# A change to a kernel

A Trainium2 kernel in raw Bass. Each change is traced through the code before it is run; then its result is given, and at the end why.

## The inputs

The reference program's inputs, by name, type and shape:

~~~text
L0_attn_x: float32 [8, 512, 128]
L0_attn_Wq: float32 [128, 128]
L0_attn_bq: float32 [128]
L0_attn_Wk: float32 [128, 128]
L0_attn_bk: float32 [128]
L0_attn_Wv: float32 [128, 128]
L0_attn_bv: float32 [128]
L0_attn_Wo: float32 [128, 128]
L0_attn_bo: float32 [128]
L0_ffn_W1: float32 [8, 128, 512]
L0_ffn_b1: float32 [8, 512]
L0_ffn_W2: float32 [8, 512, 128]
L0_ffn_b2: float32 [8, 128]
L0_ffn_Wr: float32 [128, 8]
L0_ffn_br: float32 [8]
L1_attn_Wq: float32 [128, 128]
L1_attn_Wk: float32 [128, 128]
L1_attn_Wv: float32 [128, 128]
L1_attn_Wo: float32 [128, 128]
L1_ffn_router_w: float32 [16, 128]
L1_ffn_router_b: float32 [16]
L1_ffn_w1: float32 [16, 128, 512]
L1_ffn_b1: float32 [16, 512]
L1_ffn_w2: float32 [16, 512, 128]
L1_ffn_b2: float32 [16, 128]
~~~

## The kernel

This version passes the check below. Parts that the changes do not touch are left out, as marked.

~~~python
from contextlib import ExitStack
import concourse.bass as bass
import numpy as np
from concourse import mybir
ALU = mybir.AluOpType
ACT = mybir.ActivationFunctionType
F32 = mybir.dt.float32
BF16 = mybir.dt.bfloat16
I32 = mybir.dt.int32
U32 = mybir.dt.uint32
AX_X = mybir.AxisListType.X
P = 128
D = 128
BATCHES, SEQ = 8, 512
TOKENS = BATCHES * SEQ
NT = TOKENS // P
GT = SEQ // P
NG = NT // GT
HEADS = 16
HD = D // HEADS
DFF = 512
FC = DFF // P
LN_EPS = 1e-5
CAPACITY = -(-5 * TOKENS * 2 // (4 * 16))
E0, S0 = 8, 2
E1, S1 = 16, CAPACITY // P
# ... lines 27 to 30 left out
REGION = TOKENS + S0 * P
SPARE = MOE[0]["tiles"] * S0 * P - PAIRS
ROW = D + 1
TAG = 65536.0
NEG = -3.0e38
WROW = FC * P + FC * D + FC + D
FFN0, ATTN, FFN1, LINATTN = range(4)
SUBLAYERS = [FFN0, ATTN, FFN0, FFN1, LINATTN, FFN1]
# ... lines 39 to 48 left out
V_RING = 3
# ... lines 50 to 53 left out
PAIR = 2
def constant_layout():
    at, out = 0, {}
    for name, n in [("ident", P), ("before", P), ("ones", P), ("tokid", NT), ("eoff", E1),
                    ("region", E1), ("jtab", 16), ("tile", MOE[0]["tiles"]),
# ... lines 59 to 95 left out
    at, out = 0, {}
# ... lines 97 to 100 left out
def build(nc, x_in, cst_in, w_in, ex0_in, ex1_in, out):
# ... lines 102 to 105 left out
    with ctx:
        def sb(name, shape, dt=F32):
            return ctx.enter_context(nc.sbuf_tensor(name, shape, dt))
        def sem(name):
            return ctx.enter_context(nc.semaphore(name))
        X = sb("X", [P, NT, D])
        CST = sb("CST", [P, CN])
        WT = sb("WT", [P, WN])
        BST = sb("BST", [P, NT, 6])
        LN = sb("LN", [P, 12, NT])
        MEAN, RSTD = LN[:, 0, :], LN[:, 1, :]
        YC = sb("YC", [P, 2, 2, GT, D])
        GATE = sb("GATE", [P, 2, NT])
        XS = sb("XS", [P, 2, GT, D])
        XT = sb("XT", [P, 2, SEQ])
        PS = ctx.enter_context(nc.psum_tensor("PS", [P, 8 * 512], F32))
        def bank(n, a=0, b=512):
            return PS[:, 512 * n + a:512 * n + b]
        def cst(name):
            a, n = CL[name]
            return CST[:, a:a + n]
        def wt(name):
            a, n = WL[name]
            return WT[:, a:a + n]
        ident = cst("ident")
# ... lines 131 to 149 left out
        cv = Carver()
        LG = cv([GT, E1])
        RT = [cv([GT, E1]) for _ in range(3)]
        OH = cv([2, GT, E1])
        PL = cv([2, GT, E1])
        MB = cv([2, GT, E1], BF16)
        SUM = cv([2, E1], BF16)
        SUMF = cv([E1])
        R1 = cv([20, NT])
        SLOT = cv([2, NT], U32)
# ... lines 160 to 168 left out
        XRB = cv([2, 2, GT, ROW])
        RKB = cv([2, GT * E0])
        shared = cv.at
        XR = cv([2, NT, ROW])
        WE = cv([RING, WROW])
        XP = cv([RING, S1, ROW])
        XPT = cv([PAIR, S1 * P])
        HT = cv([PAIR, FC, S1 * P])
# ... lines 177 to 182 stand in the diff
        KS = cv([QK_RING, 4, SEQ], BF16)
        QH = cv([HI_RING, 2, SEQ], BF16)
        KH = cv([HI_RING, 2, SEQ], BF16)
        PT = cv([2, 4, GT, SEQ])
        VA = cv([V_RING * GT, HEADS, HD + 1])
# ... lines 188 to 191 left out
        OT = cv([SEQ])
        RD = cv([GT, 4])
        AO = cv([GT, D])
        AT = cv([SEQ])
        QF = cv([2, SEQ])
        QT = cv([2, SEQ])
# ... lines 198 to 203 stand in the diff
        LKM = cv([2, GT, D])
        LKE = cv([2, GT, D])
        LKF = cv([2, GT, D])
        LV = cv([2, GT, D + 1])
        BD = cv([2, D + HEADS])
        LRD = cv([2, GT, HEADS])
        LDN = cv([2, GT, HEADS])
        LAO = cv([2, GT, D])
        LAT = cv([2, SEQ])
        ZERO = sb("ZERO", [P, S0, ROW])
        ones_bf = sb("ones_bf", [P, P], BF16)
        before_bf = sb("before_bf", [P, P], BF16)
        BUFS = [nc.dram_tensor("dispatched0", (E0 * REGION + SPARE, ROW), F32).ap(),
                nc.dram_tensor("dispatched1", (E1 * REGION, ROW), F32).ap()]
# ... lines 218 to 222 left out
        s_dve, s_pool_chain = sem("dve_step"), sem("pool_step")
        s_var, s_sd = sem("variance_ready"), sem("deviation_ready")
        s_xs, s_tr, s_xt = sem("xs_ready"), sem("xs_transposed"), sem("xt_ready")
        s_row = sem("rows_copied")
        s_batch = [sem(f"batch_dispatched{u}") for u in range(2)]
        s_stats, s_rk = sem("batch_stats_ready"), sem("ranks_copied")
        s_lg, s_lgc = sem("logits_done"), sem("logits_copied")
        s_gap, s_ex = sem("score_gap_ready"), sem("gap_exp_ready")
        s_sum = sem("choices_summed")
        s_mask, s_rank = sem("chosen_ready"), sem("ranks_done")
        s_counts, s_tiles, s_tails = sem("counts_done"), sem("tiles_ready"), sem("tails_cleared")
        s_slot, s_disp = sem("slots_ready"), sem("rows_dispatched")
# ... lines 235 to 240 left out
        s_yin = [sem(f"y_gathered{u}") for u in range(2)]
        s_comb = sem("group_combined")
        s_out = sem("out_stored")
        s_proj, s_rope, s_rot = sem("projected"), sem("rope_read"), sem("qk_roped")
        s_hi, s_r1, s_mid, s_lo = sem("hi_part"), sem("rest1"), sem("mid_part"), sem("lo_part")
# ... lines 246 to 261 left out
        s_ap, s_at, s_op, s_od = sem("ao_transposed"), sem("at_copied"), sem("wo_done"), sem("residual_done")
        s_lq, s_lqe, s_lqf = sem("lin_q_done"), sem("lin_q_exp"), sem("lin_q_ready")
        s_lk, s_lke, s_lkf = sem("lin_kv_done"), sem("lin_k_exp"), sem("lin_k_ready")
# ... lines 265 to 270 stand in the diff
        FFNS = [k for k in SUBLAYERS if k in (FFN0, FFN1)]
        def moe_of(f):
            return MOE[0 if FFNS[f] == FFN0 else 1]
        def first_kind(f):
            return sum(k == FFN0 for k in FFNS[:f])
# ... lines 276 to 284 left out
        def hidden_chunk(S, q):
            n = chunks_held(S)
            at = 2048 // n * (q % n)
# ... lines 288 to 297 stand in the diff
            return 0 <= n < NG
        class Chain:
            def __init__(self, eng, s):
                self.eng, self.s, self.n = eng, s, 0
            def __call__(self, ins):
                ins.then_inc(self.s, 1)
                self.n += 1
                self.eng.wait_ge(self.s, self.n)
            def many(self, *all_ins):
                for ins in all_ins:
                    ins.then_inc(self.s, 1)
                self.n += len(all_ins)
                self.eng.wait_ge(self.s, self.n)
        @block.sync
        def _(sp):
# ... lines 313 to 333 left out
            def fetches(L):
                for i in range(1, NG // 2):
                    fetch(L, i, 0)
                    fetch(L, i, 1)
            def moe(L):
# ... lines 339 to 342 left out
                S, tiles, ex = m["S"], m["tiles"], ex_in[SUBLAYERS[L] == FFN1]
                buf = BUFS[0 if S == S0 else 1]
                if S == S0:
                    sp.wait_ge(s_tiles, first_kind(f) + 1)
                    for e in range(E0):
                        end = sp.value_load(CNT[0:1, e:e + 1], min_val=e * REGION, max_val=e * REGION + TOKENS)
# ... lines 349 to 359 stand in the diff
                def load(i, c):
                    tau, r = i * RING + c, c % RING
                    if S == S0:
                        row = sp.value_load(TS[0:1, bass.ds(tau, 1)], min_val=0, max_val=E0 * REGION + SPARE - S0 * P)
                        e = sp.value_load(ET[0:1, bass.ds(tau, 1)], min_val=0, max_val=E0 - 1)
                    else:
                        row, e = tau * REGION, tau
                    if not (isinstance(i, int) and i == 0 and c < RING):
                        sp.wait_ge(s_yc, T0 + tau - (RING - 1))
# ... lines 369 to 380 left out
                for r in range(RING):
                    sp.wait_ge(s_yo[r], scattered0(f + 1, r))
                fetch(L, 0, 0)
# ... lines 384 to 389 stand in the diff
                                 QP[:, :, 0, :]).then_inc(s_qd, 16)
                def store_keys(b, n):
                    sp.dma_start(QKD[b, 1, PARTS * n:PARTS * n + PARTS].rearrange("a r t -> r a t"),
                                 QP[:, n, 1, :].unsqueeze(1).to_broadcast((P, PARTS, SEQ))).then_inc(s_qd, 16)
                def store(b):
                    sp.wait_ge(s_lo, b)
# ... lines 396 to 398 left out
                def store_first():
                    sp.wait_ge(s_lo0, 1)
# ... lines 401 to 425 left out
                for G in range(-EARLY, GROUPS):
                    b, g = G // 4, G % 4
                    if 0 <= G + 3 < GROUPS:
                        if g == 1:
                            sp.wait_ge(s_qd, STORES * (b + 2))
# ... lines 431 to 437 left out
                    elif g == 0 and batch(b + 1):
                        store(b + 1)
            for L, kind in enumerate(SUBLAYERS):
                if kind in (FFN0, FFN1):
# ... lines 442 to 447 stand in the diff
                t0 = i * (2 * GT) + u * GT
                sp.wait_ge(s_comb, i * 2 + (NG * ffn_of(L) + u + 1))
                sp.dma_start(res[:, bass.ds(t0, GT), :], X[:, bass.ds(t0, GT), :]).then_inc(s_out, 16)
# ... lines 451 to 456 left out
            sp.wait_ge(s_out, 16 * NG)
        @block.gpsimd
        def _(pool):
            nc.gpsimd.memset(ZERO[:, :, :], 0.0).then_inc(s_zero, 1)
            chain = Chain(pool, s_pool_chain)
            def moe(L):
                f = ffn_of(L)
                m, T0 = moe_of(f), TILES0[ffn_of(L)]
                S, tiles = m["S"], m["tiles"]
# ... lines 466 to 480 left out
                def scatter(i, c):
# ... lines 482 to 484 left out
                    for s in range(S):
                        pool.indirect_dma_start(YK, bass.IndirectOffsetOnAxis(ap=ID[:, r, s:s + 1], axis=0),
                                                YS[:, r, s, :], None).then_inc(s_yo[r], 16)
                whole = tiles // RING
                for i in range(0, whole):
                    for c in range(RING):
# ... lines 491 to 496 stand in the diff
                    pool.wait_ge(s_st1, b + 1)
                    deviation(cols).then_inc(s_rs1, 1)
                def rotate(b):
# ... lines 500 to 503 left out
                    pool.wait_ge(s_mid, b)
# ... lines 505 to 518 left out
            def deviation(cols):
# ... lines 520 to 543 left out
                    pool.tensor_scalar(rows[:, k, :, D], cst("tokid")[:, cols], TAG * (f + 1) + k * TOKENS, None,
                                       ALU.add).then_inc(s_pool_chain, 1)
# ... lines 546 to 552 left out
            def route_send(L, r):
# ... lines 554 to 563 left out
                more = pool.tensor_tensor(SUM[:, 1 - u, 0:E], SUM[:, u, 0:E], SUMF[:, 0:E], ALU.add)
# ... lines 565 to 569 left out
                chain(pool.tensor_tensor(w, w, cst("region")[:, 0:E].unsqueeze(1).to_broadcast((P, GT, E)), ALU.add))
# ... lines 571 to 576 left out
                pool.tensor_copy(SLOT[:, :, cols], R1[:, 9:11, cols]).then_inc(s_slot, 1)
                pool.wait_ge(s_slot, n)
                pool.wait_ge(s_row, n)
                for j in range(GT):
                    for k in range(2):
                        pool.indirect_dma_start(BUFS[0], bass.IndirectOffsetOnAxis(ap=SLOT[:, k, t0 + j:t0 + j + 1], axis=0),
                                                rows[:, k, j, :], None).then_inc(s_batch[u], 16)
            for L, kind in enumerate(SUBLAYERS):
                if kind in (FFN0, FFN1):
# ... lines 586 to 591 stand in the diff
                if i is None and not fused(L) and not hidden_route(L):
                    act.wait_ge(s_var, dev0(L) + 1)
                    act.activation(LN[:, 7, :], LN[:, 6, :], ACT.Sqrt).then_inc(s_sd, 1)
                elif i is not None and fused(L):
                    act.wait_ge(s_var, i * 2 + (dev0(L) + u + 1))
                    cols = bass.ds(i * (2 * GT) + u * GT, GT)
                    act.activation(LN[:, 7, cols], LN[:, 6, cols], ACT.Sqrt).then_inc(s_sd, 1)
            def transposed_group(L, i, u):
                act.wait_ge(s_tr, i * 2 + (rows0(L) + u + 1))
                act.activation(XT[:, u, :], bank(u), ACT.Copy).then_inc(s_xt, 1)
            def moe(L):
                f = ffn_of(L)
                m, T0 = moe_of(f), TILES0[ffn_of(L)]
                S, tiles = m["S"], m["tiles"]
# ... lines 606 to 609 left out
                def rows(i, u, more=True):
# ... lines 611 to 640 left out
            def attention(L):
                def front_rows(b):
                    act.wait_ge(s_tr, rows0(L) + b + 1)
                    act.activation(XT[:, 0, :], bank(7), ACT.Copy).then_inc(s_xt, 1)
# ... lines 645 to 660 left out
                def batch_rows(r):
                    act.wait_ge(s_tr2, r + 1)
                    act.activation(XT[:, 1, :], bank(7), ACT.Copy).then_inc(s_xt2, 1)
                def ranks(r):
                    act.wait_ge(s_rank, NG * ffn_of(L + 1) + r + 1)
                    act.activation(RKB[:, r % 2, :], bank(7, 0, GT * E0), ACT.Copy).then_inc(s_rk, 1)
# ... lines 667 to 682 left out
                def out_rows(b):
                    act.wait_ge(s_ap, b + 1)
                    act.activation(AT[:, :], bank(7), ACT.Copy).then_inc(s_at, 1)
                def step(G, j):
# ... lines 687 to 709 left out
                    if j == 1 and g == 0 and batch(b + 1) and b + 1 > 0:
                        middle_part(b + 1)
                first_parts()
                for G in range(4 - EARLY, GROUPS + LATE):
# ... lines 714 to 753 stand in the diff
                elif kind == ATTN:
                    attention(L)
                else:
                    linear(L)
        @block.tensor
        def _(pe):
            pe.wait_ge(s_cst, 16)
            pe.wait_ge(s_wt, 16)
            def transpose_group(L, i, u):
                pe.wait_ge(s_xs, i * 2 + (rows0(L) + u + 1))
                for j in range(GT):
                    mm = pe.transpose(bank(u, P * j, P * j + P), XS[:, u, j, :], ident)
                mm.then_inc(s_tr, 1)
            def moe(L):
                f = ffn_of(L)
                m, T0 = moe_of(f), TILES0[ffn_of(L)]
                E, S, tiles = m["E"], m["S"], m["tiles"]
                wr = wt("r0" if SUBLAYERS[L] == FFN0 else "r1")
                N = S * P
                def logits(i, u):
                    pe.wait_ge(s_xt, i * 2 + (rows0(L) + u + 1))
                    if not (isinstance(i, int) and i == 0):
                        pe.wait_ge(s_lgc, i * 2 + (NG * f + u - 1))
                    for j in range(GT):
                        mm = pe.matmul(bank(2 + u, E * j, E * j + E), XT[:, u, P * j:P * j + P], wr,
                                       start=True, stop=True)
                    mm.then_inc(s_lg, 1)
# ... lines 781 to 847 left out
                def steps(i):
                    for c in range(1, RING + 1):
                        turn(i, c + 1)
                        hidden(i, c)
                        outputs(i, c - 1)
# ... lines 853 to 861 left out
            def attention(L):
                def turn_front(b):
                    pe.wait_ge(s_xs, rows0(L) + b + 1)
                    for a in range(GT):
                        mm = pe.transpose(bank(7, P * a, P * a + P), XS[:, b % 2, a, :], ident)
                    mm.then_inc(s_tr, 1)
# ... lines 868 to 916 left out
                def turn_out(b):
                    pe.wait_ge(s_td, 4 * b + 4)
                    for a in range(GT):
                        mm = pe.transpose(bank(7, P * a, P * a + P), AO[:, a, :], ident)
                    mm.then_inc(s_ap, 1)
                def project(b):
                    pe.wait_ge(s_at, b + 1)
                    for a in range(GT):
                        mm = pe.matmul(bank(7, P * a, P * a + P), AT[:, P * a:P * a + P], wt("wo"),
                                       start=True, stop=True)
                    mm.then_inc(s_op, 1)
                fr = ffn_of(L + 1)
                def turn_rows(r):
                    pe.wait_ge(s_xs2, r + 1)
                    for a in range(GT):
                        mm = pe.transpose(bank(7, P * a, P * a + P), XRB[:, r % 2, 0, a, 0:D], ident)
                    mm.then_inc(s_tr2, 1)
# ... lines 934 to 1016 left out
                pe.wait_ge(s_xt, rows0(L) + 1)
                for n in range(4):
                    pe.matmul(bank(n), wt(("wq", "wqr", "wk", "wkr")[n]), XT[:, 0, :], start=True, stop=True)\
                      .then_inc(s_proj, 1)
                read = (s_xt, rows0(L) + 1)
                for G in range(4 - EARLY, GROUPS + LATE):
# ... lines 1023 to 1100 stand in the diff
                elif kind == ATTN:
                    attention(L)
                else:
                    linear(L)
        @block.vector
        def _(dve):
            chain = Chain(dve, s_dve)
            def group_stats(t0):
                for j in range(GT):
                    ins = dve.bn_stats(BST[:, bass.ds(t0 + j, 1), :].rearrange("p a b -> p (a b)"),
                                       X[:, bass.ds(t0 + j, 1), :].rearrange("p a b -> p (a b)"))
                return ins
# ... lines 1113 to 1157 left out
            def scale(L, i, u, steps):
                if fused(L):
                    scaling(L, bass.ds(i * (2 * GT) + GT * u, GT), i * 2 + u, steps)
            def front_steps(L):
                return (7 if L == 0 else 8) + 5 if fused(L) else 0
            def normalise(L, i, u, *waits):
                for s, n in waits:
                    dve.wait_ge(s, n)
                for j in range(GT):
                    t = i * (2 * GT) + (GT * u + j)
                    ins = dve.tensor_scalar(XS[:, u, j, :], X[:, bass.ds(t, 1), :].rearrange("p a b -> p (a b)"),
                                            MEAN[:, bass.ds(t, 1)], RSTD[:, bass.ds(t, 1)],
                                            ALU.subtract, ALU.mult)
                ins.then_inc(s_xs, 1)
# ... lines 1172 to 1174 left out
                E, S, tiles = m["E"], m["S"], m["tiles"]
# ... lines 1176 to 1179 left out
                        dve.tensor_scalar(XR[:, k, :, D], cst("tokid"), tag + k * TOKENS, None, ALU.add)\
# ... lines 1181 to 1196 left out
                    def best(k, scores):
                        m_, i_ = r[k][:, bass.ds(t0, GT)], r[2 + k][:, bass.ds(t0, GT)]
                        steps(dve.tensor_reduce(m_, scores, AX_X, ALU.max))
                        steps(dve.tensor_tensor(w[0], scores, m_.unsqueeze(2).to_broadcast((P, GT, E)), ALU.is_equal))
                        steps(dve.tensor_tensor(w[1], w[0], every("eoff"), ALU.mult))
                        steps(dve.tensor_reduce(i_, w[1], AX_X, ALU.min))
                        steps(dve.tensor_tensor(oh[k], every("eoff"), i_.unsqueeze(2).to_broadcast((P, GT, E)),
                                                ALU.is_equal))
# ... lines 1205 to 1257 left out
                    dve.tensor_tensor(CNT[:, :], n_e, cst("region")[:, 0:E], ALU.add).then_inc(s_dve, 1)
# ... lines 1259 to 1338 left out
            def attention(L):
# ... lines 1340 to 1423 left out
                def residual(b):
                    dve.wait_ge(s_op, b + 1)
                    xb = X[:, b * GT:b * GT + GT, :]
                    dve.tensor_tensor(xb, bank(7).rearrange("p (a b) -> p a b", a=GT), xb, ALU.add)\
                       .then_inc(s_od, 1)
                    dve.wait_ge(s_od, b + 1)
                    chain(dve.tensor_tensor(xb, xb, wt("bo").unsqueeze(1).to_broadcast((P, GT, D)), ALU.add))
                    group_stats(b * GT).then_inc(s_stats, 1)
# ... lines 1432 to 1509 left out
                low_first(1)
                for G in range(4 - EARLY, GROUPS + LATE):
                    for j in range(4):
# ... lines 1513 to 1586 stand in the diff
            dve.tensor_copy(before_bf[:, :], cst("before"))
            chain(dve.tensor_copy(ones_bf[:, :], cst("ones")))
            for L, kind in enumerate(SUBLAYERS):
# ... lines 1590 to 1592 left out
                elif kind == ATTN:
                    attention(L)
                else:
# ... lines 1596 to 1602 stand in the diff
    from concourse import mybir as _mybir
    from concourse.bass_utils import run_bass_kernel_spmd as _run
    a = {k: np.asarray(v) for k, v in inputs.items()}
# ... lines 1606 to 1645 left out
~~~

## The check

Each version is built for the chip and then run in the instruction-level simulator with its race detector on. The run must end, and the outputs must be finite and agree with the reference within bounds. A version can fail by a data race, a semaphore race, a deadlock, NaN or inf, wrong values, a read of memory that it has not written, or a refusal by the build. The simulator fills memory that was never written with NaN and refuses most reads of bytes that still belong to an earlier tile. The race detector takes semaphore waits and drains, with what follows from them, as order. Queue order serves between TensorE's matmuls and transposes, except in the row-tile case below; on another engine it does not order a compute instruction's write after an earlier compute instruction's read, whatever the distance. It also counts as data races, when nothing orders them, two engines on one PSUM bank and 32-partition quadrant, reads included; two matmuls from different row tiles of one tiling mode into one bank and quadrant; and two Pool instructions in which different Q7 cores both read or both write the same 16 partitions, the cores being counted from each operand's start partition. A wait on an engine's compute instruction covers its earlier compute instructions. Most reads of SBUF or PSUM bytes last written under another tensor's name are refused, padding included.

## Change 1, to the kernel above

~~~diff
--- before.py
+++ after.py
@@ -177,6 +177,7 @@
         YS = cv([RING, S1, D])
         IDF = cv([RING, 3, S1])
         ID = cv([RING, S1], U32)
+        behind = cv.at
         cv = Carver()
         cv.at = shared
         QS = cv([QK_RING, 4, SEQ], BF16)
@@ -198,6 +199,7 @@
         QR = cv([2, SEQ])
         QP = cv([PARTS, 2, SEQ], BF16)
         cv = Carver()
+        cv.at = behind
         LQM = cv([2, SEQ])
         LQE = cv([2, SEQ])
         LQF = cv([2, SEQ])
@@ -265,6 +267,12 @@
         s_lv, s_kv, s_bd = sem("lin_v_ready"), sem("kv_done"), sem("kv_masked")
         s_ln, s_lao, s_la, s_lat = sem("lin_num_done"), sem("lin_out_ready"), sem("lin_out_t"), sem("lin_at_copied")
         s_lo2, s_lres = sem("lin_wo_done"), sem("lin_residual_done")
+        s_l1v, s_l1d, s_l1x = sem("lin_variance_ready"), sem("lin_deviation_ready"), sem("lin_rows_ready")
+        s_l1t, s_l1c = sem("lin_rows_turned"), sem("lin_rows_copied")
+        s_l2v, s_l2d, s_l2x = sem("next_variance_ready"), sem("next_deviation_ready"), sem("next_rows_ready")
+        s_l2t, s_l2c = sem("next_rows_turned"), sem("next_rows_copied")
+        s_l1m, s_l2m = sem("lin_rows_centred"), sem("next_rows_centred")
+        s_lmin, s_pl = sem("negative_part_ready"), sem("ranks_read")
         block = ctx.enter_context(nc.Block())
         def ffn_of(L):
             return sum(k in (FFN0, FFN1) for k in SUBLAYERS[:L])
@@ -288,10 +296,12 @@
             return PS[:, at:at + S * P]
         def fused(L):
             return L == 0 or SUBLAYERS[L - 1] in (FFN0, FFN1) and SUBLAYERS[L] in FUSED
+        def under_attention(L):
+            return L > 0 and SUBLAYERS[L - 1] == ATTN
         def hidden_route(L):
-            return L > 0 and SUBLAYERS[L - 1] == ATTN
+            return L > 0 and SUBLAYERS[L - 1] in (ATTN, LINATTN)
         def dev0(L):
-            return sum(0 if hidden_route(j) or SUBLAYERS[j] == ATTN else NG if fused(j) else 1 for j in range(L))
+            return sum(0 if hidden_route(j) or SUBLAYERS[j] in (ATTN, LINATTN) else NG if fused(j) else 1 for j in range(L))
         def rows0(L):
             return NG * sum(not hidden_route(j) for j in range(L))
         def batch(n):
@@ -349,11 +359,11 @@
                         sp.dma_start(buf[bass.ds(end, S0 * P), :].rearrange("(p r) c -> p r c", p=P),
                                      ZERO[:, :, :]).then_inc(s_tails, 16)
                     sp.wait_ge(s_tails, 16 * E0 * (first_kind(f) + 1))
-                if hidden_route(L):
+                if under_attention(L):
                     for u in range(2):
                         sp.wait_ge(s_batch[u], 16 * 2 * GT * (NG // 2))
                 else:
-                    sp.wait_ge(s_disp, 16 * 2 * NT * sum(k in (FFN0, FFN1) and not hidden_route(j)
+                    sp.wait_ge(s_disp, 16 * 2 * NT * sum(k in (FFN0, FFN1) and not under_attention(j)
                                                          for j, k in enumerate(SUBLAYERS[:L + 1])))
                 if f == 0:
                     sp.wait_ge(s_cleared, CLEARED)
@@ -384,6 +394,8 @@
                 fetch(L, 0, 1)
                 if L + 1 < len(SUBLAYERS) and not fused(L + 1):
                     fetches(L)
+            def linear(L):
+                fetches(L - 1)
             def attention(L):
                 def store_queries(b, n):
                     sp.dma_start(QKD[b, 0, PARTS * n:PARTS * n + PARTS].rearrange("a r t -> r a t"),
@@ -442,6 +454,8 @@
                     moe(L)
                 elif kind == ATTN:
                     attention(L)
+                else:
+                    linear(L)
             L = len(SUBLAYERS) - 1
             res = out.rearrange("(t p) d -> p t d", p=P)
             def deliver(i, u):
@@ -491,6 +505,35 @@
                         scatter(i, c)
                 for c in range(RING * whole, tiles):
                     scatter(0, c)
+            def linear(L):
+                f = ffn_of(L + 1)
+                pool.wait_ge(s_l1v, 1)
+                chain(pool.memset(LN[:, 7, :], -0.5))
+                def deviation_of(b, s_in, s_out):
+                    a = [LN[:, k, b * GT:b * GT + GT] for k in range(12)]
+                    pool.wait_ge(s_in, b + 1)
+                    chain(pool.tensor_tensor(a[9], a[6], a[7], ALU.pow))
+                    chain(pool.tensor_tensor(a[10], a[9], a[9], ALU.mult))
+                    chain(pool.tensor_tensor(a[11], a[10], a[6], ALU.mult))
+                    chain(pool.tensor_scalar(a[10], a[11], -0.5, 1.5, ALU.mult, ALU.add))
+                    pool.tensor_tensor(a[1], a[9], a[10], ALU.mult).then_inc(s_out, 1)
+                def dispatch(r, half):
+                    pool.wait_ge(s_row, NG * f + r + 1)
+                    pool.wait_ge(s_slot, NG * f + r + 1)
+                    for j in range(2 * half, 2 * half + 2):
+                        t = r * GT + j
+                        for k in range(2):
+                            pool.indirect_dma_start(BUFS[1], bass.IndirectOffsetOnAxis(ap=SLOT[:, k, t:t + 1], axis=0),
+                                                    XR[:, k, t, :], None).then_inc(s_disp, 16)
+                for i in range(-1, NG + 2):
+                    if batch(i - 2):
+                        dispatch(i - 2, 0)
+                    if batch(i + 1):
+                        deviation_of(i + 1, s_l1v, s_l1d)
+                    if batch(i - 2):
+                        dispatch(i - 2, 1)
+                    if batch(i):
+                        deviation_of(i, s_l2v, s_l2d)
             def attention(L):
                 def deviations(b):
                     cols = slice(b * GT, b * GT + GT)
@@ -586,6 +629,8 @@
                     moe(L)
                 elif kind == ATTN:
                     attention(L)
+                else:
+                    linear(L)
         @block.scalar
         def _(act):
             def deviation(L, i=None, u=0):
@@ -714,40 +759,76 @@
                     for j in range(4):
                         step(G, j)
             def linear(L):
-                deviation(L)
-                def front(i, u):
-                    n = i * 2 + (u + 1)
-                    act.wait_ge(s_lq, n)
-                    act.activation(LQE[:, u], bank(4), ACT.Exp).then_inc(s_lqe, 1)
-                    act.wait_ge(s_lk, n)
-                    if not (isinstance(i, int) and i == 0):
-                        act.wait_ge(s_kv, n - 2)
-                    act.activation(LV[:, u, :, 0:D],
-                                   PS[:, 1024:2048].rearrange("p (a b) -> p a b", a=GT)[:, :, D:2 * D],
-                                   ACT.Copy).then_inc(s_lv, 1)
-                    act.activation(LKE[:, u],
-                                   PS[:, 1024:2048].rearrange("p (a b) -> p a b", a=GT)[:, :, 0:D],
-                                   ACT.Exp).then_inc(s_lke, 1)
-                def back(i, u):
-                    n = i * 2 + (u + 1)
-                    act.wait_ge(s_la, n)
-                    act.activation(LAT[:, u], bank(7), ACT.Copy).then_inc(s_lat, 1)
-                def both(i, u, i2, u2, more=True):
-                    front(i, u)
-                    if more:
-                        transposed_group(L, i + u, 1 - u)
-                    back(i2, u2)
-                transposed_group(L, 0, 0)
-                transposed_group(L, 0, 1)
-                front(0, 0)
-                both(0, 1, 0, 0)
-                for i in range(1, NG // 2 - 1):
-                    both(i, 0, i - 1, 1)
-                    both(i, 1, i, 0)
-                i = NG // 2 - 1
-                both(i, 0, i - 1, 1)
-                both(i, 1, i, 0, False)
-                back(i, 1)
+                f = ffn_of(L + 1)
+                def centre(rows, b, s, s_mid):
+                    act.wait_ge(s, b + 1)
+                    for j in range(GT):
+                        t = b * GT + j
+                        ins = act.activation(rows[:, j, 0:D], X[:, t, :], ACT.Identity, bias=LN[:, 8, t:t + 1])
+                    ins.then_inc(s_mid, 1)
+                def scale(rows, b, s_mid, s_in, s_out):
+                    act.wait_ge(s_mid, b + 1)
+                    act.wait_ge(s_in, b + 1)
+                    for j in range(GT):
+                        t = b * GT + j
+                        ins = act.activation(rows[:, j, 0:D], rows[:, j, 0:D], ACT.Identity, scale=RSTD[:, t:t + 1])
+                    ins.then_inc(s_out, 1)
+                def front_centre(b):
+                    if b >= 2:
+                        act.wait_ge(s_l1t, b - 1)
+                    centre(XS[:, b % 2], b, s_l1v, s_l1m)
+                def front_scale(b):
+                    scale(XS[:, b % 2], b, s_l1m, s_l1d, s_l1x)
+                def front_rows(b):
+                    act.wait_ge(s_l1t, b + 1)
+                    if b > 0:
+                        act.wait_ge(s_lk, b)
+                    act.activation(XT[:, 0, :], bank(0), ACT.Copy).then_inc(s_l1c, 1)
+                def features(b):
+                    u = b % 2
+                    kv = PS[:, 1024:2048].rearrange("p (a b) -> p a b", a=GT)
+                    act.wait_ge(s_lq, b + 1)
+                    if b >= 2:
+                        act.wait_ge(s_lqf, b - 1)
+                    act.activation(LQM[:, u], bank(1), ACT.Relu, scale=-1.0).then_inc(s_lmin, 1)
+                    act.wait_ge(s_lk, b + 1)
+                    if b >= 2:
+                        act.wait_ge(s_kv, b - 1)
+                    act.activation(LV[:, u, :, 0:D], kv[:, :, D:2 * D], ACT.Copy).then_inc(s_lv, 1)
+                    act.activation(LKM[:, u], kv[:, :, 0:D], ACT.Relu, scale=-1.0).then_inc(s_lmin, 1)
+                    act.wait_ge(s_lmin, 2 * b + 2)
+                    act.activation(LQE[:, u], LQM[:, u], ACT.Exp, scale=-1.0).then_inc(s_lqe, 1)
+                    act.activation(LKE[:, u], LKM[:, u], ACT.Exp, scale=-1.0).then_inc(s_lke, 1)
+                def out_rows(b):
+                    act.wait_ge(s_la, b + 1)
+                    act.activation(LAT[:, b % 2], bank(7), ACT.Copy).then_inc(s_lat, 1)
+                def batch_centre(r):
+                    centre(XR[:, 0, r * GT:r * GT + GT], r, s_l2v, s_l2m)
+                def batch_scale(r):
+                    scale(XR[:, 0, r * GT:r * GT + GT], r, s_l2m, s_l2d, s_l2x)
+                def batch_rows(r):
+                    act.wait_ge(s_l2t, r + 1)
+                    if r > 0:
+                        act.wait_ge(s_lg, NG * f + r)
+                    act.activation(XT[:, 1, :], bank(0), ACT.Copy).then_inc(s_l2c, 1)
+                def second_rows(r):
+                    act.wait_ge(s_l2x, r + 1)
+                    act.activation(XR[:, 1, r * GT:r * GT + GT, 0:D], XR[:, 0, r * GT:r * GT + GT, 0:D], ACT.Copy)\
+                       .then_inc(s_row, 1)
+                for i in range(-1, NG + 1):
+                    if batch(i - 1):
+                        batch_centre(i - 1)
+                        batch_scale(i - 1)
+                        batch_rows(i - 1)
+                        second_rows(i - 1)
+                    if batch(i + 1):
+                        front_centre(i + 1)
+                    if batch(i):
+                        out_rows(i)
+                    if batch(i + 1):
+                        front_scale(i + 1)
+                        front_rows(i + 1)
+                        features(i + 1)
             for L, kind in enumerate(SUBLAYERS):
                 if kind in (FFN0, FFN1):
                     moe(L)
@@ -1023,78 +1104,103 @@
                     for j in range(4):
                         read = step(G, j, read)
             def linear(L):
-                KVb = PS[:, 1024:2048].rearrange("p (a b) -> p a b", a=GT)
-                def f1(i, u):
-                    transpose_group(L, i, u)
-                def f2(i, u):
-                    n = i * 2 + (u + 1)
-                    pe.wait_ge(s_xt, n + rows0(L))
-                    pe.matmul(bank(4), wt("lq"), XT[:, u, :], start=True, stop=True).then_inc(s_lq, 1)
-                def f3(i, u):
-                    n = i * 2 + (u + 1)
-                    if not (isinstance(i, int) and i == 0 and u == 0):
-                        pe.wait_ge(s_lv, n - 1)
-                        pe.wait_ge(s_lkf, n - 1)
+                f = ffn_of(L + 1)
+                def turn_front(b):
+                    pe.wait_ge(s_l1x, b + 1)
+                    if b >= 2:
+                        pe.wait_ge(s_l2c, b - 1)
                     for j in range(GT):
-                        mm = pe.matmul(KVb[:, j, :], XT[:, u, P * j:P * j + P], wt("lkv"), start=True, stop=True)
+                        mm = pe.transpose(bank(0, P * j, P * j + P), XS[:, b % 2, j, :], ident)
+                    mm.then_inc(s_l1t, 1)
+                def queries(b):
+                    pe.wait_ge(s_l1c, b + 1)
+                    if b > 0:
+                        pe.wait_ge(s_lqf, b)
+                    pe.matmul(bank(1), wt("lq"), XT[:, 0, :], start=True, stop=True).then_inc(s_lq, 1)
+                def keys_values(b):
+                    if b > 0:
+                        pe.wait_ge(s_lkf, b)
+                    for j in range(GT):
+                        mm = pe.matmul(PS[:, 1024 + 256 * j:1280 + 256 * j], XT[:, 0, P * j:P * j + P], wt("lkv"),
+                                       start=True, stop=True)
                     mm.then_inc(s_lk, 1)
-                def b1(i, u):
-                    n = i * 2 + (u + 1)
-                    pe.wait_ge(s_lkf, n)
-                    pe.wait_ge(s_lv, n)
-                    pe.wait_ge(s_lqf, n)
+                def sums(b):
+                    pe.wait_ge(s_lkf, b + 1)
+                    pe.wait_ge(s_lv, b + 1)
+                    if b >= 2:
+                        pe.wait_ge(s_pl, b - 1)
                     for j in range(GT):
-                        mm = pe.matmul(bank(4, 0, D + 1), LKF[:, u, j, :], LV[:, u, j, :],
+                        mm = pe.matmul(bank(4, 0, D + 1), LKF[:, b % 2, j, :], LV[:, b % 2, j, :],
                                        start=(j == 0), stop=(j == GT - 1))
                     mm.then_inc(s_kv, 1)
-                def b2(i, u):
-                    n = i * 2 + (u + 1)
-                    pe.wait_ge(s_bd, n)
+                def numerators(b):
+                    pe.wait_ge(s_bd, b + 1)
+                    pe.wait_ge(s_lqf, b + 1)
+                    if b > 0:
+                        pe.wait_ge(s_lao, b)
                     for j in range(GT):
                         mm = pe.matmul(PS[:, 2560 + 256 * j:2560 + 256 * j + D + HEADS],
-                                       LQF[:, u, P * j:P * j + P], BD[:, u, :], start=True, stop=True)
+                                       LQF[:, b % 2, P * j:P * j + P], BD[:, b % 2, :], start=True, stop=True)
                     mm.then_inc(s_ln, 1)
-                def b3(i, u):
-                    n = i * 2 + (u + 1)
-                    pe.wait_ge(s_lao, n)
+                def turn_out(b):
+                    pe.wait_ge(s_lao, b + 1)
+                    if b > 0:
+                        pe.wait_ge(s_lres, b)
                     for j in range(GT):
-                        mm = pe.transpose(bank(7, P * j, P * j + P), LAO[:, u, j, :], ident)
+                        mm = pe.transpose(bank(7, P * j, P * j + P), LAO[:, b % 2, j, :], ident)
                     mm.then_inc(s_la, 1)
-                def b4(i, u):
-                    n = i * 2 + (u + 1)
-                    pe.wait_ge(s_lat, n)
+                def project(b):
+                    pe.wait_ge(s_lat, b + 1)
                     for j in range(GT):
-                        mm = pe.matmul(bank(7, P * j, P * j + P), LAT[:, u, P * j:P * j + P], wt("lo"),
+                        mm = pe.matmul(bank(7, P * j, P * j + P), LAT[:, b % 2, P * j:P * j + P], wt("lo"),
                                        start=True, stop=True)
                     mm.then_inc(s_lo2, 1)
-                def both(i, u, i2, u2, more=True):
-                    b1(i2, u2)
-                    pe.wait_ge(s_bd, i2 * 2 + (u2 + 1))
-                    f2(i, u)
-                    b2(i2, u2)
-                    f3(i, u)
-                    if more:
-                        f1(i + u, 1 - u)
-                    if not (isinstance(i2, int) and i2 == 0 and u2 == 0):
-                        pe.wait_ge(s_lres, i2 * 2 + u2)
-                    b3(i2, u2)
-                    b4(i2, u2)
-                f1(0, 0)
-                f1(0, 1)
-                f2(0, 0)
-                f3(0, 0)
-                both(0, 1, 0, 0)
-                for i in range(1, NG // 2 - 1):
-                    both(i, 0, i - 1, 1)
-                    both(i, 1, i, 0)
-                i = NG // 2 - 1
-                both(i, 0, i - 1, 1)
-                both(i, 1, i, 0, False)
-                b1(i, 1)
-                b2(i, 1)
-                pe.wait_ge(s_lres, NG - 1)
-                b3(i, 1)
-                b4(i, 1)
+                def turn_rows(r):
+                    pe.wait_ge(s_l2x, r + 1)
+                    pe.wait_ge(s_l1c, min(r + 2, NG))
+                    for j in range(GT):
+                        mm = pe.transpose(bank(0, P * j, P * j + P), XR[:, 0, r * GT + j, 0:D], ident)
+                    mm.then_inc(s_l2t, 1)
+                def logits(r):
+                    pe.wait_ge(s_l2c, r + 1)
+                    if r + 1 < NG:
+                        pe.wait_ge(s_bd, r + 2)
+                    else:
+                        pe.wait_ge(s_pl, r)
+                    for j in range(GT):
+                        mm = pe.matmul(bank(4, E1 * j, E1 * j + E1), XT[:, 1, P * j:P * j + P], wt("r1"),
+                                       start=True, stop=True)
+                    mm.then_inc(s_lg, 1)
+                def ranks(r):
+                    pe.wait_ge(s_mask, NG * f + r + 1)
+                    m_ = MB[:, r % 2].rearrange("p a b -> p (a b)")
+                    pe.matmul(bank(4, 0, GT * E1), before_bf[:, :], m_, start=True, stop=False)
+                    for j in range(GT - 1):
+                        pe.matmul(bank(4, E1 * (j + 1), E1 * GT).rearrange("p (a b) -> p a b", b=E1), ones_bf[:, :],
+                                  m_[:, E1 * j:E1 * j + E1].unsqueeze(1).to_broadcast((P, GT - 1 - j, E1)),
+                                  start=False, stop=False)
+                    pe.matmul(bank(4, 0, GT * E1).rearrange("p (a b) -> p a b", b=E1), ones_bf[:, :],
+                              SUM[:, r % 2].unsqueeze(1).to_broadcast((P, GT, E1)), start=False, stop=True)\
+                      .then_inc(s_rank, 1)
+                for i in range(-1, NG + 1):
+                    if batch(i):
+                        sums(i)
+                    if batch(i - 1):
+                        turn_rows(i - 1)
+                    if batch(i):
+                        numerators(i)
+                    if batch(i - 1):
+                        logits(i - 1)
+                    if batch(i):
+                        turn_out(i)
+                        project(i)
+                    if batch(i + 1):
+                        turn_front(i + 1)
+                    if batch(i - 1):
+                        ranks(i - 1)
+                    if batch(i + 1):
+                        queries(i + 1)
+                        keys_values(i + 1)
             for L, kind in enumerate(SUBLAYERS):
                 if kind in (FFN0, FFN1):
                     moe(L)
@@ -1513,74 +1619,125 @@
                         step(G, j)
                 dve.wait_ge(s_od, NG)
             def linear(L):
-                KVb = PS[:, 1024:2048].rearrange("p (a b) -> p a b", a=GT)
-                def f1(i, u):
-                    if isinstance(i, int) and i == 0:
-                        normalise(L, i, u)
+                f, E = ffn_of(L + 1), E1
+                for k in range(2):
+                    dve.tensor_scalar(XR[:, k, :, D], cst("tokid"), TAG * (f + 1) + k * TOKENS, None, ALU.add)\
+                       .then_inc(s_dve, 1)
+                    chain.n += 1
+                chain(dve.memset(SUM[:, 0], 0.0))
+                chain(dve.memset(LV[:, :, :, D:D + 1], 1.0))
+                def gather(b, k):
+                    g = ffn_of(L - 1)
+                    if k == 0:
+                        dve.wait_ge(s_yin[b % 2], 32 * (NG // 2 * g + b // 2 + 1))
+                    for j in range(GT):
+                        t = b * GT + j
+                        ins = dve.scalar_tensor_tensor(out=X[:, t, :], in0=YC[:, b % 2, k, j, :],
+                                                       scalar=GATE[:, k, t:t + 1], in1=X[:, t, :],
+                                                       op0=ALU.mult, op1=ALU.add)
+                    if k == 0:
+                        chain(ins)
                     else:
-                        normalise(L, i, u, (s_tr, i * 2 + (rows0(L) + u - 1)))
-                def f2(i, u, steps):
-                    n = i * 2 + (u + 1)
-                    dve.wait_ge(s_lqe, n)
-                    steps(dve.tensor_scalar(LQM[:, u], LQE[:, u], 1.0, None, ALU.min))
-                    if not (isinstance(i, int) and i == 0):
-                        dve.wait_ge(s_ln, n - 2)
-                    dve.scalar_tensor_tensor(out=LQF[:, u], in0=bank(4), scalar=0.0, in1=LQM[:, u],
-                                             op0=ALU.max, op1=ALU.add).then_inc(s_lqf, 1)
-                def f3(i, u, steps):
-                    n = i * 2 + (u + 1)
-                    dve.wait_ge(s_lke, n)
-                    steps(dve.tensor_scalar(LKM[:, u], LKE[:, u], 1.0, None, ALU.min))
-                    dve.scalar_tensor_tensor(out=LKF[:, u], in0=KVb[:, :, 0:D], scalar=0.0, in1=LKM[:, u],
-                                             op0=ALU.max, op1=ALU.add).then_inc(s_lkf, 1)
-                def b1(i, u):
-                    n = i * 2 + (u + 1)
-                    dve.wait_ge(s_kv, n)
-                    dve.tensor_tensor(BD[:, u, 0:D], bank(4, 0, D), cst("blockmask"), ALU.mult)
-                    dve.tensor_scalar(BD[:, u, D:D + HEADS], cst("headmask"), bank(4, D, D + 1), None, ALU.mult)\
+                        ins.then_inc(s_comb, 1)
+                        dve.wait_ge(s_comb, NG * g + b + 1)
+                def moments(b, s):
+                    t0 = b * GT
+                    a = [LN[:, k, t0:t0 + GT] for k in range(12)]
+                    chain(group_stats(t0))
+                    chain.many(*[dve.bn_aggr(LN[:, 0:10:9, t], BST[:, t, :]) for t in range(t0, t0 + GT)])
+                    dve.tensor_scalar(a[8], a[0], -1.0, None, ALU.mult)
+                    dve.tensor_scalar(a[6], a[9], LN_EPS, None, ALU.add).then_inc(s, 1)
+                def features(b):
+                    u = b % 2
+                    dve.wait_ge(s_lqe, b + 1)
+                    if b >= 2:
+                        dve.wait_ge(s_ln, b - 1)
+                    dve.scalar_tensor_tensor(out=LQF[:, u], in0=bank(1), scalar=1.0, in1=LQE[:, u],
+                                             op0=ALU.add, op1=ALU.max).then_inc(s_lqf, 1)
+                    dve.wait_ge(s_lke, b + 1)
+                    if b >= 2:
+                        dve.wait_ge(s_kv, b - 1)
+                    dve.scalar_tensor_tensor(out=LKF[:, u],
+                                             in0=PS[:, 1024:2048].rearrange("p (a b) -> p a b", a=GT)[:, :, 0:D],
+                                             scalar=1.0, in1=LKE[:, u], op0=ALU.add, op1=ALU.max).then_inc(s_lkf, 1)
+                def by_head(b):
+                    dve.wait_ge(s_kv, b + 1)
+                    dve.tensor_tensor(BD[:, b % 2, 0:D], bank(4, 0, D), cst("blockmask"), ALU.mult)
+                    dve.tensor_scalar(BD[:, b % 2, D:D + HEADS], cst("headmask"), bank(4, D, D + 1), None, ALU.mult)\
                        .then_inc(s_bd, 1)
-                def b2(i, u, steps):
-                    n = i * 2 + (u + 1)
+                def divide(b):
+                    u = b % 2
                     num = PS[:, 2560:2560 + 256 * GT].rearrange("p (a b) -> p a b", a=GT)
-                    dve.wait_ge(s_ln, n)
-                    steps(dve.tensor_scalar(LDN[:, u], num[:, :, D:D + HEADS], 1e-6, None, ALU.add))
-                    steps(dve.reciprocal(LRD[:, u], LDN[:, u]))
+                    dve.wait_ge(s_ln, b + 1)
+                    chain(dve.tensor_scalar(LDN[:, u], num[:, :, D:D + HEADS], 1e-6, None, ALU.add))
+                    chain(dve.reciprocal(LRD[:, u], LDN[:, u]))
                     dve.tensor_tensor(LAO[:, u].rearrange("p a (h d) -> p a h d", h=HEADS),
                                       num[:, :, 0:D].rearrange("p a (h d) -> p a h d", h=HEADS),
                                       LRD[:, u].unsqueeze(3).to_broadcast((P, GT, HEADS, HD)), ALU.mult)\
                        .then_inc(s_lao, 1)
-                def b4(i, u, steps):
-                    n = i * 2 + (u + 1)
-                    dve.wait_ge(s_lo2, n)
-                    t0 = i * (2 * GT) + GT * u
-                    xb = X[:, bass.ds(t0, GT), :]
+                def residual(b):
+                    xb = X[:, b * GT:b * GT + GT, :]
+                    dve.wait_ge(s_lo2, b + 1)
                     dve.tensor_tensor(xb, bank(7).rearrange("p (a b) -> p a b", a=GT), xb, ALU.add)\
                        .then_inc(s_lres, 1)
-                    dve.wait_ge(s_lres, n)
-                    steps(group_stats(t0))
-                def both(i, u, i2, u2, steps, more=True):
-                    b1(i2, u2)
-                    f2(i, u, steps)
-                    b2(i2, u2, steps)
-                    if more:
-                        f1(i + u, 1 - u)
-                    f3(i, u, steps)
-                    b4(i2, u2, steps)
-                f1(0, 0)
-                f1(0, 1)
-                chain(dve.memset(LV[:, :, :, D:D + 1], 1.0))
-                f2(0, 0, chain)
-                f3(0, 0, chain)
-                both(0, 1, 0, 0, chain)
-                for i in range(1, NG // 2 - 1):
-                    both(i, 0, i - 1, 1, chain)
-                    both(i, 1, i, 0, chain)
-                i = NG // 2 - 1
-                both(i, 0, i - 1, 1, chain)
-                both(i, 1, i, 0, chain, False)
-                b1(i, 1)
-                b2(i, 1, chain)
-                b4(i, 1, chain)
+                    dve.wait_ge(s_lres, b + 1)
+                    moments(b, s_l2v)
+                lg = LG[:, :, 0:E]
+                w = [RT[k][:, :, 0:E] for k in range(3)]
+                oh = [OH[:, k, :, 0:E] for k in range(2)]
+                eoff = cst("eoff").unsqueeze(1).to_broadcast((P, GT, E))
+                def choose(r):
+                    u, n, cols = r % 2, NG * f + r + 1, slice(r * GT, r * GT + GT)
+                    R = [R1[:, k, cols] for k in range(4)]
+                    def best(k, scores):
+                        chain(dve.tensor_reduce(R[k], scores, AX_X, ALU.max))
+                        chain(dve.tensor_tensor(w[0], scores, R[k].unsqueeze(2).to_broadcast((P, GT, E)),
+                                                ALU.is_equal))
+                        chain(dve.tensor_tensor(w[1], w[0], eoff, ALU.mult))
+                        chain(dve.tensor_reduce(R[2 + k], w[1], AX_X, ALU.min))
+                        chain(dve.tensor_tensor(oh[k], eoff, R[2 + k].unsqueeze(2).to_broadcast((P, GT, E)),
+                                                ALU.is_equal))
+                    dve.wait_ge(s_lg, n)
+                    dve.tensor_tensor(lg, bank(4, 0, GT * E).rearrange("p (a b) -> p a b", a=GT),
+                                      wt("rb1").rearrange("p (a b) -> p a b", a=GT), ALU.add).then_inc(s_lgc, 1)
+                    dve.wait_ge(s_lgc, n)
+                    best(0, lg)
+                    chain(dve.scalar_tensor_tensor(out=w[2], in0=oh[0], scalar=NEG, in1=lg,
+                                                   op0=ALU.mult, op1=ALU.add))
+                    best(1, w[2])
+                    m_ = MB[:, u].rearrange("p a b -> p (a b)").rearrange("p (a b) -> p a b", a=GT)
+                    dve.tensor_tensor(m_, oh[0], oh[1], ALU.add).then_inc(s_mask, 1)
+                    dve.wait_ge(s_mask, n)
+                    chain(dve.tensor_reduce(SUMF[:, 0:E], m_.rearrange("p a b -> p b a"), AX_X, ALU.add))
+                    chain(dve.tensor_tensor(SUM[:, 1 - u, 0:E], SUM[:, u, 0:E], SUMF[:, 0:E], ALU.add))
+                def place(r):
+                    n, cols = NG * f + r + 1, slice(r * GT, r * GT + GT)
+                    dve.wait_ge(s_rank, n)
+                    dve.tensor_tensor(w[0], bank(4, 0, GT * E).rearrange("p (a b) -> p a b", a=GT),
+                                      cst("region").unsqueeze(1).to_broadcast((P, GT, E)), ALU.add).then_inc(s_pl, 1)
+                    dve.wait_ge(s_pl, r + 1)
+                    chain(dve.tensor_tensor(PL[:, :, :, 0:E], OH[:, :, :, 0:E],
+                                            w[0].unsqueeze(1).to_broadcast((P, 2, GT, E)), ALU.mult))
+                    chain(dve.tensor_reduce(R1[:, 9:11, cols], PL[:, :, :, 0:E], AX_X, ALU.add))
+                    dve.tensor_copy(SLOT[:, :, cols], R1[:, 9:11, cols]).then_inc(s_slot, 1)
+                for i in range(-1, NG + 1):
+                    if batch(i):
+                        features(i)
+                    if batch(i + 1):
+                        gather(i + 1, 0)
+                    if batch(i):
+                        by_head(i)
+                    if batch(i + 1):
+                        gather(i + 1, 1)
+                        moments(i + 1, s_l1v)
+                    if batch(i):
+                        divide(i)
+                    if batch(i - 1):
+                        choose(i - 1)
+                    if batch(i):
+                        residual(i)
+                    if batch(i - 1):
+                        place(i - 1)
             dve.wait_ge(s_x[0], 16)
             dve.wait_ge(s_cst, 16)
             dve.wait_ge(s_wt, 16)
@@ -1596,7 +1753,7 @@
                     linear(L)
 CLEARED = 16 * (E1 + SPARE // (S0 * P))
 STORES = 16 * 2 * PARTS
-FUSED = (ATTN, FFN1)
+FUSED = (ATTN, FFN1, LINATTN)
 LOADS = 16 * 2
 def kernel(**inputs):
     import concourse.bacc as _bacc
~~~

### Trace

1. Hunks in order.
- `behind = cv.at` is taken after `ID`; the linear buffers LQM..LAT start there instead of at 0, so they no longer overlay LG..ID, XR, XRB.
- New semaphores `s_l1*`, `s_l2*`, `s_lmin`, `s_pl`.
- `hidden_route` now covers FFN1 after LINATTN; `under_attention` keeps the old meaning; `dev0` drops LINATTN.
- sync: `moe` waits choose by `under_attention`; `linear` calls `fetches(L - 1)`; FUSED gains LINATTN.
- gpsimd: new `linear`: pow deviations and dispatch into BUFS[1].
- scalar, tensor, vector: `linear` rewritten, batches in a loop of i = -1..NG (NG = 8).

2. Layers: 0 FFN0, 1 ATTN, 2 FFN0, 3 FFN1, 4 LINATTN, 5 FFN1. `fused(4)` becomes true; `hidden_route` holds for 2 and 5. FFN0 at L=2 is followed by fused L=3, and L=3 by fused L=4. In sync `moe(3)`, `if L + 1 < len(SUBLAYERS) and not fused(L + 1): fetches(L)` is now false, and `linear(4)` calls `fetches(3)`, i = 1..3. `fetch(L,0,0)` and `fetch(L,0,1)` are in `moe`. The reader is `gather(b,0)`: `s_yin[b % 2] >= 32*(4g + b//2 + 1)`, g = 3: b=0 needs 32*13. One fetch is two 16-increments, 4 per layer per u. Consistent. The reuse wait inside `fetch` is left out; it presumably uses s_comb, which `gather(b,1)` increments once per batch, reaching NG*g+b+1.

3. Does `rows0` match? `rows0(L)` counts NG for each earlier non-hidden layer, with LINATTN at 4 counted as non-hidden. It would give a wrong value at L=5 if s_tr/s_xt/s_xs were awaited there, since linear no longer increments these. Layer 5 is hidden, and the same holds at L=2, where the attention layer increments s_xs itself. Layer 5 is last, so no later layer uses the count. `deliver` uses s_comb only.

4. PSUM banks: 0 transposes for both streams; 1 queries; 2-3 KV; 4 sums, logits, ranks; 5-6 numerators; 7 output. TensorE order for trip i: sums(i), turn_rows(i-1), numerators(i), logits(i-1), turn_out(i), project(i), turn_front(i+1), ranks(i-1), queries(i+1), keys_values(i+1).
- Bank 0: turn_front(b) writes after s_l2c >= b-1, i.e. batch_rows(b-2) read done, which is the turn_rows of trip i = b-1. For b = 1 at i = 0: the previous content was turn_front(0), read by front_rows(0), s_l1c 1. At i=0, sums(0) waits s_lkf, which follows keys_values and queries, which waited s_l1c. Ordered. turn_rows(r) at i=r+1 waits `s_l1c >= min(r+2, 8)`: front_rows(r+1), done. Closed.
- Bank 1: queries(b) waits s_lqf >= b; the ACT Relu read of bank 1 precedes LQE, hence s_lqf. DVE reads bank 1 after s_lqe, itself after the Relu (s_lmin >= 2b+2). No collision.
- Banks 2-3: the LV copy and Relu on ACT precede the LKE Exp, through `s_lmin`; the DVE read follows s_lke. keys_values(b) waits s_lkf. Closed.

5. Bank 4. sums(i) at b>=2 waits s_pl >= i-1, i.e. place(i-2) read. Sums(1) at i=1: by_head(0) must have read bank 4. PE at i=0 ran numerators(0), which waited s_bd >= 1. Ordered. logits(r) at i=r+1 waits s_bd >= r+2 = i+1, by_head(i). For r = 7 it waits s_pl >= 7: place(6); by_head(7) came before in numerators(7). ranks(r) waits s_mask, which follows the s_lgc wait on DVE. by_head's first tensor_tensor has no increment, but the following instruction's increment covers earlier ones. BD write at b reuses BD[b%2]: numerators(b-2) read it, and DVE waited s_ln in divide(b-2). Closed.

6. `ranks` accumulation: the first matmul has start=True over 64 columns, the next ones start=False, all within bank 4. The logits group closed with start/stop per 16 columns. `SUM[:, r % 2]` has shape E1; DVE clears SUM[:,0] for the full 16. At u=1 SUM[:,1] was written fully by choose(0). Is ranks(r)'s read of SUM ordered after its write? choose(r-1) writes SUM[1-u], chained; choose(r) later increments s_mask. choose(r) writes SUM[1-u] while ranks(r-1), which read it, was awaited by place(r-1) through s_rank. MB[:,u] was read by ranks(r-2). Both closed.

7. Deadlock check by hand. DVE trip i: features(i), gather(i+1,0), by_head(i), gather(i+1,1), moments(i+1), divide(i), choose(i-1), residual(i), place(i-1). ACT trip i: batch_centre/scale/rows/second(i-1), front_centre(i+1), out_rows(i), front_scale, front_rows, features(i+1).
- i=-1: DVE gather(0), moments(0) -> s_l1v 1. Pool: memset, deviation 0 -> s_l1d. ACT centre, scale -> s_l1x; PE turns; ACT rows; PE queries, KV; ACT features.
- i=0: DVE features(0); PE sums(0); by_head(0); moments(1) -> s_l1v 2; numerators; divide; turn_out. ACT front_centre(1), out_rows(0) after s_la; project; residual(0) -> moments -> s_l2v 1. PE turn_front(1) needs s_l1x 2 from ACT front_scale(1), needing s_l1d 2. Pool at i=0: deviation(1), then deviation(0) second stream.
- i=1: ACT batch_centre(0) needs s_l2v 1, batch_scale(0) s_l2d 1, batch_rows(0) needs turn_rows(0) (s_l2x 1, s_l1c 2): PE sums(1) precedes and needs features(1) from ACT trip 0 and DVE. Fine. PE logits(0) needs s_bd 2: DVE by_head(1). DVE choose(0) needs s_lg; then residual(1) needs project(1), after ACT out_rows(1), which follows batch_rows(0), front_centre(2) with s_l1t >= 1 and s_l1v 3 from DVE moments(2), before divide(1). place(0) needs ranks(0), which stands after turn_front(2), needing front_scale(2): s_l1d 3, Pool trip 1. Pool trip 1 does deviation(2) first. Fine.
- i=2: Pool dispatch(0,0) needs s_slot 1 (place(0), DVE trip 1) and s_row. ACT second_rows(0) ran. No cycle.
- i=8: PE turn_rows(7), logits(7), ranks(7); DVE choose(7), place(7); ACT batch(7). Pool loops to NG+1=9, dispatching 7. Ends.

8. Semaphore bases: choose waits `s_lg >= NG*f+r+1`, f = ffn_of(5) = 3 (FFNs before 4: L=0,2,3, and 5 itself is index 3). Earlier FFNs make 24 s_lg increments, 8 each. `gather` uses g = ffn_of(3) = 2, not 3 as step 2 said: b=0 needs 32*(4*2+1) = 32*9, matching two earlier layers of 4. s_row: does FFN1 at L=3 increment it NG times? The printed `pool.wait_ge(s_row, n)` in route_send with f-based counts suggests per-batch counting; the lines that would settle it are left out. `s_disp` count of 16*2*NT per FFN not under attention: Pool dispatch issues 8*4*2 = 64 = 2*NT. Good.

9. Data. `moments`: `LN[:, 0:10:9, t]` writes rows 0 and 9 (mean, variance). Row 9 is then used as Pool's scratch a[9]. For the second stream, DVE bn_aggr rewrites rows 0 and 9 for batch b after residual(b); Pool's a[9] read finished before s_l1d -> ACT -> PE -> s_lres. a[8] read by ACT centre, complete by s_l1x. RSTD row 1 likewise. DVE's tensor_scalar a[8] and a[6]: the s increment on the second covers both. The memset of LN[:,7] waits s_l1v 1; the earlier writer was ACT deviation in layer 3 (s_sd), read by DVE before. ordered through s_l1v. The Pool pow reads a[7], written by the same Pool with chain. a[6] changed by DVE for stream 2 after Pool's stream 1 read. Values: rstd = y(1.5-0.5 y²v), correct. ACT Identity with bias -mean then scale rstd: correct.

10. Features: elu+1 = max(x+1, exp(min(x,0))): Relu(-x) = -min(x,0), Exp with scale -1. For x>0, x+1 > 1; for x<0, exp(x) >= 1+x. Correct. LQM rewrite at b>=2 waits s_lqf >= b-1, which follows LQE(b-2); LQE read by DVE also closed. LKM and LKE rewrites: s_kv >= b-1 follows s_lkf(b-1). LAT at b>=2: project(b-2) read LAT; s_la b+1 is later on the PE. LAO, LDN: LAO(b-2) read by turn_out(b-2), DVE waited s_lo2 in residual. XS reuse waits s_l1t >= b-1. XT[:,0] waits s_lk >= b, XT[:,1] s_lg. Closed.

11. XR in layer 5: `XR[:, 0, ...]` overlays attention buffers (shared), and layer 3 FFN used XR itself. DVE writes XR[:,k,:,D] at the start of linear: were layer 3's dispatch reads of XR done? s_disp was awaited by sync, then tiles, then YK gathers; but DVE's tag write precedes the `s_yin` wait in `gather(0,0)`. DVE in moe(3), however, copied tile data loaded after s_disp, s_yc and so on (XP to XPT is turned by PE/DVE); DVE's final instructions of that layer plausibly wait on late tiles, lines left out. SUM and OH in layer 3 are safe by the same chain. Does XR[:, 0, :, 0:D], read in stream 2 by ACT second_rows, Pool DMA: s_row is a later increment than s_l2x, which covers the scale. Tag columns: Pool's dispatch reads them via s_slot from DVE. Closed.

12. Space: `behind` sits after the FFN buffers; adding LQM..LAT: 2*512*3 floats, LKM/LKE/LKF 3*1024, LV 1032, BD 288, LRD/LDN 128, LAO 1024, LAT 1024: 9640 floats plus LQM..LQF 3072 already included; about 38.6 KB. The total depends on omitted lines, so no sum can be formed. WE weights prefetch into the ring for layer 5 during linear is the evident reason for `behind`; LV is first written there by memset and Copy, BD and others written before read.

13. Engine rules: Pool touches only SBUF; ALU.pow on Pool is tensor_tensor; the Trainium skill does not say whether it is legal, and `deviation` in attention is partly omitted. DVE two PSUM inputs: none; `by_head` pointer scalar in PSUM does not count. LN 12-row views fine. Layer 5's `moe` hidden parts lie in omitted lines and share the L=2 path keyed on `hidden_route`; sync T0 for FFN1 needs no s_tiles.

14. The riskiest access is bank 4, shared by three uses, closed by `pe.wait_ge(s_pl, b - 1)` and `pe.wait_ge(s_bd, r + 2)`; next the tag write into XR and the space of `behind`, which rest partly on lines left out. No printed line shows a fault, so a pass is forecast, with a residual chance of a race or a build refusal.

Verdict before the run: it passes the check (chance of passing: 69 in 100).

### Result

The version passed the check. It also gave the right result on a Trainium2 chip.

## Why change 1 passed

A near version failed with a data race:

~~~text
PsumBankConflict: PSUM bank conflict (core 0): PE WRITE(PS) and the earlier DVE READ(PS) both use PSUM bank 4, partitions 0-31, and nothing orders them: the earlier instruction is DVE instruction #2488 and engine PE is only synchronized with DVE instructions through #2487.
Prior Instruction I-20484 : DVE TensorTensor wait:S[ranks_done]>=31 out=[dt.float32@arena_set+64:[[40320, 128], [1, 64]]] in=[dt.float32@PS_set+2048:[[4096, 128], [1, 64]], dt.float32@CST_set+432:[[1790, 128], [0, 4], [1, 16]]] op=AluOpType.add  update:S[ranks_read]++1
[cut]
~~~

From that version to this one:

~~~diff
--- before.py
+++ after.py
@@ -1164,5 +1164,8 @@
                 def logits(r):
                     pe.wait_ge(s_l2c, r + 1)
-                    pe.wait_ge(s_bd, min(r + 2, NG))
+                    if r + 1 < NG:
+                        pe.wait_ge(s_bd, r + 2)
+                    else:
+                        pe.wait_ge(s_pl, r)
                     for j in range(GT):
                         mm = pe.matmul(bank(4, E1 * j, E1 * j + E1), XT[:, 1, P * j:P * j + P], wt("r1"),
~~~

Bank 4 carries `sums`, `logits` and `ranks`, and DVE reads it in `by_head`, `choose` and `place`. The easiest place to break is the last trip, i = 8, where `logits(7)` overwrites the bank.

For r below 7, `pe.wait_ge(s_bd, r + 2)` waits for `by_head(r+1)`, which DVE issues one trip after `place(r-1)`. A wait on an engine's compute instruction covers its earlier compute instructions, so that read is covered. There is no `by_head(8)`. The near version's `min(r + 2, NG)` gives 8, which is `by_head(7)` in DVE trip 7, ahead of `place(6)` at that trip's end. That read stayed open.

The message fits. `S[ranks_done]>=31` is 8*3 + 6 + 1, so I-20484 is the first instruction of `place(6)`, and it increments `ranks_read`. PE was ordered only through #2487, likely the end of `moments(7)`, reached through `turn_rows(7)`. The PE write is not named; it is likely `logits(7)`. Here `pe.wait_ge(s_pl, r)` asks for 7, which is `place(6)` itself.

The deciding rule is in the message: two engines on one PSUM bank and quadrant need an order. The Trainium skill's PSUM page calls such overlap a hardware error. The near version on a chip: not run.

The trace in hindsight. The forecast was right. Step 5 decided it: "For r = 7 it waits s_pl >= 7: place(6)". It did not say that `by_head(r+1)` covers `place(r-1)` for smaller r, and step 14 named only the `s_bd` wait and `sums`' `s_pl` wait.

Step 2 is false: "g = 3: b=0 needs 32*13". `ffn_of(3)` is 2, so 32*9, as step 8 corrects. Step 12 is false: "9640 floats". LRD and LDN hold 128 each, so the listed tensors sum to 9768 floats, about 39.1 KB and not 38.6. Its "evident reason" for `behind`, a WE prefetch during linear, rests on no printed line; the reason that the diff prints is that `choose` and `place` now use LG to SLOT, and `linear` uses XR, while the linear buffers are live.

The row counts of `s_row` in step 8, row 7's earlier users in step 9 and the tag write into XR in step 11 rested on left-out lines or a guess. The result settles for this version that the space suffices and that `ALU.pow` on Pool is accepted and works on the chip.

To carry over. When a software-pipelined loop orders a PSUM bank's reuse through another stage's semaphore, check the drain trips: where that stage no longer runs, a clamped count may stop covering the last read, and some wait must still cover that read.
